# A change to a kernel

A Trainium2 kernel in raw Bass. Each change is traced through the code before it is run; then its result is given, and at the end why.

## The inputs

From the reference program:

~~~python
kernel_name = 'mk_vit_tower_d1_tok_img512_r4_8607b3'
~~~

The reference program's inputs, by name, type and shape:

~~~text
x: float32 [128, 3, 64, 64]
L0_tok_w: float32 [128, 768]
L0_tok_b: float32 [128]
L0_attn_qkv_w: float32 [384, 128]
L0_attn_proj_w: float32 [128, 128]
L0_attn_proj_b: float32 [128]
L0_ffn_router_w: float32 [128, 8]
L0_ffn_router_b: float32 [8]
L0_ffn_Wi: float32 [8, 128, 512]
L0_ffn_Wh: float32 [8, 128, 512]
L0_ffn_b: float32 [8, 512]
L0_ffn_Wo: float32 [8, 128, 128]
L0_ffn_bo: float32 [8, 128]
~~~

## The kernel

This version passes the check below. Parts that the changes do not touch are left out, as marked.

~~~python
from contextlib import ExitStack
import concourse.bass as bass
from concourse import mybir
ALU = mybir.AluOpType
ACT = mybir.ActivationFunctionType
AX_X = mybir.AxisListType.X
F32 = mybir.dt.float32
F16 = mybir.dt.float16
I32 = mybir.dt.int32
P = 128
IMAGES = 128
PATCHES = 16
TOKENS = IMAGES * PATCHES
KCH = 6
DH = 16
EXPERTS, TOPK = 8, 2
GATES = 4 * P
ROW_TILES = 4
SUPER = ROW_TILES * P
NSUPER = TOKENS // SUPER
TILES = NSUPER * ROW_TILES
STREAMS = 2
ROUNDS = NSUPER // STREAMS
# ... lines 24 to 26 left out
BIG = 3.0e38
TINY = 2.0 ** -100
W_TOP = 1024.0
# ... lines 30 to 35 stand in the diff
BODIES = IMAGES // UNROLL
C_IDENT = 0
C_BAND = 128
# ... lines 39 to 41 left out
def vit_moe_lstm_kernel(nc, patches, tok_w, tok_b, qkv_w, proj_w, proj_b, router_w, router_b,
                        w_in, w_hid, gate_b, w_out, out_b, consts, out):
    with ExitStack() as ctx:
        def sb(name, shape, dt=F32):
            return ctx.enter_context(nc.sbuf_tensor(name, shape, dt))
        def sem(name):
            return ctx.enter_context(nc.semaphore(name))
        quads = [ctx.enter_context(nc.psum_tensor(f"quad{z}", [P, 4, 512], F32)) for z in range(2)]
        gate_bank = [[quads[0][:, 2 * g + par, :] for par in range(2)] for g in range(2)]
        turned = [quads[1][:, g, :] for g in range(2)]
        yT_bank, y_bank = (quads[1][:, 2 + n, 0:P] for n in range(2))
        cst = sb("cst", [P, C_COLS])
        ident = cst[:, C_IDENT:C_IDENT + P]
        tokw = sb("tokw", [P, KCH, P])
        tokb = sb("tokb", [P, 1])
        qkvw = sb("qkvw", [P, 3, P])
        projw = sb("projw", [P, P])
# ... lines 59 to 75 stand in the diff
                 "axT": 2 * SUPER, "oT": SUPER}
        work = sb("work", [P, sum(sizes.values())])
        B = []
        for flat in (work[:, :], mix[:, :, :].rearrange("p e n -> p (e n)")):
            at, one = 0, {}
            for name, size in sizes.items():
# ... lines 82 to 87 left out
            one["ax"] = one["kx"]
            one["kx"] = one["kx"].rearrange("p (h n) -> p h n", h=2)
            B.append(one)
# ... lines 91 to 113 stand in the diff
            q_copied v_copied kx_ready scores_ready split_ready shifted exp_ready p_ready ax_ready axT_ready
            heads_ready oT_ready proj_ready h2_ready xn2_ready xn2_tr xn2T_ready xT_hi xT_lo router_ready ck_tr
            ckT_ready scr_stored m_in c_in gates_ready ifg_ready o_ready prod_ready c_ready tr_ready thc_ready
            h_ready hid_ready low_ready hc_done mixed""".split()
        pair = {n: [sem(f"{n}{z}") for z in range(2)] for n in names}
# ... lines 119 to 122 left out
        def _(sp):
            def load_patches(z, i):
                tokens = bass.ds((i * STREAMS + z) * SUPER, SUPER)
                for chunks, arrived in ((slice(0, KCH // 2), "patches_first"), (slice(KCH // 2, KCH), "patches_in")):
                    sp.dma_start(B[z]["pt"][:, chunks, :], patches_v[:, chunks, tokens]
                                 ).then_inc(pair[arrived][z], 16)
            sp.dma_start(tokw[:, :, :], tok_w.rearrange("(c p) n -> p c n", p=P)).then_inc(S["tok_w_in"], 16)
            load_patches(0, 0)
            sp.dma_start(tokb[:, :], tok_b).then_inc(S["w_small_in"], 16)
            sp.dma_start(cst[:, :], consts).then_inc(S["const_in"], 16)
            load_patches(1, 0)
            sp.dma_start(qkvw[:, :, :], qkv_w.rearrange("p (t n) -> p t n", t=3)).then_inc(S["w_small_in"], 16)
            sp.dma_start(projw[:, :], proj_w).then_inc(S["w_small_in"], 16)
# ... lines 136 to 161 stand in the diff
            def store_tile(t, n):
                sp.wait_ge(S["y_ready"], n)
                sp.sem_inc(S["passed"])
                sp.dma_start(out_v[:, bass.ds(t, 1), :], h2[:, bass.ds(t, 1), :]).then_inc(S["y_out"], 16)
            def store_routing(n):
                z, window = n % STREAMS, slice(n * SUPER, (n + 1) * SUPER)
                sp.wait_ge(pair["ckT_ready"][z], n // STREAMS + 1)
                for scr, src in ((scr_m, maskT[16:32, window]), (scr_c, ckT[0:16, window])):
                    sp.dma_start(scr[bass.ds(n * 32, 32), :, :].rearrange("s k b -> k s b"),
                                 src.rearrange("k (s b) -> k s b", b=PATCHES)).then_inc(pair["scr_stored"][z], 16)
            store_routing(0)
            store_routing(1)
            sp.wait_ge(pair["scr_stored"][0], 32)
            for half in range(2):
                load_masks(half, half)
# ... lines 177 to 180 left out
            for z in range(STREAMS):
                sp.wait_ge(pair["scr_stored"][z], 32 * ROUNDS)
            def steps(j, first, last):
                for u in range(0, UNROLL, 4):
# ... lines 185 to 187 left out
                    sp.wait_ge(S["xm_ready"], s + 2)
                    load_masks(n, 0)
                    sp.wait_ge(S["xm_ready"], s + 4)
                    load_masks(n + 1, 1)
                    sp.wait_ge(pair["hc_done"][1], s + 2 + 2)
                    sp.sem_inc(S["passed"])
                    load_weights(n, 0)
                    sp.wait_ge(pair["hc_done"][1], s + 4 + 2)
                    sp.sem_inc(S["passed"])
# ... lines 197 to 204 left out
            sp.wait_ge(S["y_out"], 16 * BODIES)
        @block.tensor
        def _(pe):
# ... lines 208 to 223 left out
            pe.wait_ge(S["tok_w_in"], 16)
            for z in range(STREAMS):
                embed(z, 0)
            pe.wait_ge(S["w_small_in"], 16 * 6)
            pe.wait_ge(S["const_in"], 16)
            def attention(i, last):
# ... lines 230 to 233 left out
                for z in range(STREAMS):
                    pe.wait_ge(pair["xn_ready"][z], i + 1)
                    turn_rows(z, 2, [B[z]["xn"][:, t, :] for t in range(ROW_TILES)], "xn_tr")
                for z in range(STREAMS):
                    xnT = B[z]["xnT"]
                    pe.wait_ge(pair["xnT_ready"][z], i + 1)
                    pe.matmul(quads[z][:, 0, :], qkvw[:, 0, :], xnT, start=True, stop=True)
                    pe.matmul(quads[z][:, 1, :], qkvw[:, 1, :], xnT, start=True, stop=True)
                    for t in range(ROW_TILES):
                        m = pe.matmul(tiles(z, 3)[t], xnT[:, t * P:(t + 1) * P], qkvw[:, 2, :], start=True, stop=True)
                    m.then_inc(pair["qkv_ready"][z], 1)
                warm_up(1, 2, 1)
                for z in range(STREAMS):
                    qT, kx = B[z]["qT"], B[z]["kx"]
# ... lines 248 to 254 stand in the diff
                                tok = slice(t * P + 32 * j, t * P + 32 * j + 32)
                                m = pe.matmul(quads[z][32 * j:32 * j + 32, c, t * 64:(t + 1) * 64],
                                              qT[32 * c:32 * c + 32, tok], kx[32 * c:32 * c + 32, :, tok],
                                              start=True, stop=True)
                    m.then_inc(pair["scores_ready"][z], 1)
                if not last:
# ... lines 261 to 264 left out
                if last:
                    warm_up(1, 3, KCH)
                else:
                    embed(1, i + 1)
                for z in range(STREAMS):
                    vt, axT = B[z]["vt"], B[z]["axT"].rearrange("p (r q) -> p r q", q=32)
# ... lines 271 to 277 stand in the diff
                                b0 = c * 8 + t * 2
                                m = pe.matmul(quads[z][32 * c:32 * c + 32, j, t * 64:(t + 1) * 64],
# ... lines 280 to 282 left out
                for z in range(STREAMS):
                    pe.wait_ge(pair["oT_ready"][z], i + 1)
                    for t in range(ROW_TILES):
# ... lines 286 to 289 left out
                for z in range(STREAMS):
                    pe.wait_ge(pair["xn2_ready"][z], i + 1)
                    turn_rows(z, 1, [B[z]["xn"][:, t, :] for t in range(ROW_TILES)], "xn2_tr")
                for z in range(STREAMS):
                    pe.wait_ge(pair["xn2T_ready"][z], i + 1)
                    for t in range(ROW_TILES):
# ... lines 296 to 304 stand in the diff
                for t in range(ROW_TILES):
                    m = pe.transpose(tiles(z, bank)[t][0:4 * EXPERTS, :], ck[:, n * ROW_TILES + t, :], ident)
                m.then_inc(pair["ck_tr"][z], 1)
            warm_up(1, 0, 3)
            def gates(g, par):
                return gate_bank[g][par]
            def from_inputs(g, s, par, passes=range(3)):
                pe.wait_ge(S["xm_ready"], s + 1)
                for n in passes:
                    part, w = ((0, IN_HI), (0, IN_LO), (1, IN_HI))[n]
                    for q in range(4):
                        e = 4 * g + q
                        pe.matmul(gates(g, par)[32 * q:32 * q + 32], xm[:, par, part, 32 * e:32 * e + 32],
                                  w16[:, e, w, :], start=n == 0, stop=False)
            def from_hidden(g, s, par, passes=range(3)):
                for n in passes:
                    part, w = ((0, HID_HI), (0, HID_LO), (1, HID_HI))[n]
                    if n == 0:
                        pe.wait_ge(pair["h_ready"][g], s + 1)
                    if n == 2:
                        pe.wait_ge(pair["low_ready"][g], s + 1)
# ... lines 326 to 336 left out
            pe.wait_ge(S["w_ready"], 1)
            pe.wait_ge(S["zeroed"], 1)
            for z in range(STREAMS):
                pe.wait_ge(pair["ckT_ready"][z], ROUNDS)
# ... lines 341 to 343 left out
            def output(t, operands):
                tokens = bass.ds(t * P, P)
                for n in operands:
                    if n == 0:
                        pe.wait_ge(S["yT_ready"], t + 1)
                        for g in range(2):
                            pe.wait_ge(pair["mixed"][g], t * UNROLL + (UNROLL + 1))
# ... lines 351 to 360 left out
            def steps(j, first, last):
                for u in range(UNROLL):
                    s, par = j * UNROLL + u, u % 2
# ... lines 364 to 384 left out
            output(BODIES - 1, range(EXPERTS + 1))
            turn_output(BODIES - 1)
        @block.scalar
        def _(act):
            def copy(z, i, after, dst, bank, ready):
                act.wait_ge(pair[after][z], i + 1)
                act.activation(dst, quads[z][:, bank, :], ACT.Copy).then_inc(pair[ready][z], 1)
            def own_head(z, dst, src, n, scale=C_OWN):
                return act.activation(dst, src, ACT.Identity, scale=cst[:, scale + n:scale + n + 1])
            act.wait_ge(S["w_small_in"], 16 * 6)
            act.wait_ge(S["const_in"], 16)
            def embedding(z, i):
                act.wait_ge(pair["embedded"][z], i + 1)
                act.activation(B[z]["hT"], quads[z][:, 0, :], ACT.Identity, bias=tokb[:, 0:1]
# ... lines 399 to 404 stand in the diff
                for z in range(STREAMS):
                    copy(z, i, "xn_tr", B[z]["xnT"], 2, "xnT_ready")
                for z in range(STREAMS):
                    act.wait_ge(pair["qkv_ready"][z], i + 1)
                    own_head(z, B[z]["kx"][:, 0, :], quads[z][:, 1, :], 0)
                    own_head(z, B[z]["kx"][:, 1, :], quads[z][:, 1, :], 1).then_inc(pair["kx_ready"][z], 1)
                for z in range(STREAMS):
                    act.wait_ge(pair["scores_ready"][z], i + 1)
                    s_all = quads[z][:, :, 0:256].rearrange("p c (r i k) -> p c r i k", i=2, k=PATCHES)
                    for n, dst in enumerate(("s_b", "s_e")):
# ... lines 415 to 426 stand in the diff
                        ins = own_head(z, B[z]["ax"].rearrange("p (r k) -> p r k", k=32)
# ... lines 428 to 433 stand in the diff
                    act.wait_ge(pair["h2_ready"][z], i + 1)
                    act.activation(h2[:, bass.ds((i * STREAMS + z) * ROW_TILES, ROW_TILES), :], B[z]["h1"], ACT.Copy)
                for z in range(STREAMS):
                    copy(z, i, "xn2_tr", B[z]["xnT"], 1, "xn2T_ready")
# ... lines 438 to 452 stand in the diff
                    act.wait_ge(pair["gates_ready"][g], s + 1)
                act.activation(gt[:, g, gates], gate_bank[g][par][:, gates], ACT.Tanh, scale=unscale[:, g:g + 1]
                               ).then_inc(pair[ready][g], 1)
            def cell_tanh(g, s):
                act.wait_ge(pair["tr_ready"][g], s + 1)
                act.activation(thc[:, g, :], turned[g][:, P:2 * P], ACT.Tanh, scale=0.5
                               ).then_inc(pair["thc_ready"][g], 1)
            IFG, O = slice(0, 3 * P), slice(3 * P, 4 * P)
            act.wait_ge(S["w_ready"], 1)
            gate_tanh(0, 0, 0, IFG, "ifg_ready")
            def copy_output(t):
                act.wait_ge(S["yT_psum"], t + 1)
                act.activation(yT, yT_bank, ACT.Copy).then_inc(S["yT_ready"], 1)
            def steps(j, first, last):
                for u in range(UNROLL):
                    s, par = j * UNROLL + u, u % 2
# ... lines 469 to 471 left out
                    gate_tanh(1, s, par, IFG, "ifg_ready")
                    cell_tanh(0, s)
                    gate_tanh(1, s, par, O, "o_ready")
                    cell_tanh(1, s)
                    if not (last and u == UNROLL - 1):
                        gate_tanh(0, s + 1, 1 - par, IFG, "ifg_ready")
            steps(0, True, False)
            with act.Fori(1, BODIES - 1) as j:
# ... lines 480 to 482 left out
        @block.vector
        def _(dve):
# ... lines 485 to 508 stand in the diff
                    if before[z] is not None:
                        done, per_round, n = before[z]
# ... lines 511 to 513 left out
                    ins = op(z)
                    if ready is not None:
                        before[z] = (pair[ready][z], times[0], times[1])
                        ins.then_inc(pair[ready][z], 1)
                    else:
                        count[0] += 1
                        before[z] = (S["dve_done"], LINKS, count[0])
                        ins.then_inc(S["dve_done"], 1)
                def both(op, after=None, times=(1, 1), ready=None):
                    for z in range(STREAMS):
                        one(z, op, after, times, ready)
                def joint(op, waits=True):
# ... lines 526 to 530 left out
                    op().then_inc(S["dve_done"], 1)
                def tt(out, a, b, op):
                    return dve.tensor_tensor(out, a, b, op)
# ... lines 534 to 541 left out
                def layernorm(src, after, ready, src_op=None):
                    for z in range(STREAMS):
# ... lines 544 to 548 left out
                        for t in range(ROW_TILES):
                            count[0] += 1
                            dve.bn_stats(bn[:, z, t, :], B[z][src][:, t, :]).then_inc(S["dve_done"], 1)
# ... lines 552 to 563 left out
                    for _ in range(NEWTON):
                        joint(lambda: stt(t, y, -0.5, y, ALU.mult, ALU.mult))
                        joint(lambda: tt(t, t, var, ALU.mult))
                        joint(lambda: stt(y, t, 1.5, y, ALU.add, ALU.mult))
                    dve.wait_ge(S["dve_done"], i * LINKS + count[0])
                    for z in range(STREAMS):
                        for t in range(ROW_TILES):
                            ins = ts(B[z]["xn"][:, t, :], B[z][src][:, t, :], st[:, z, 0, t:t + 1],
                                     st[:, z, 4, t:t + 1], ALU.subtract, ALU.mult)
                        ins.then_inc(pair[ready][z], 1)
                        before[z] = (pair[ready][z], 1, 1)
                def keys(a):
                    return a.rearrange("p (r k) -> p r k", k=PATCHES)
                def per_row(z, n):
                    return small(z, n, 32).unsqueeze(2).to_broadcast([P, 32, PATCHES])
                def own_col(n):
                    return cst[:, C_OWN + n:C_OWN + n + 1]
# ... lines 581 to 590 stand in the diff
                    one(z, lambda z: tt(keys(B[z]["s_b"]), keys(B[z]["s_a"]), band, ALU.add))
                    one(z, lambda z: dve.tensor_reduce(small(z, 0, 32), keys(B[z]["s_b"]), AX_X, ALU.max))
                    one(z, lambda z: tt(keys(B[z]["s_b"]), keys(B[z]["s_b"]), per_row(z, 0), ALU.subtract),
                        None, (2, w + 1), "shifted")
                for z in range(STREAMS):
                    one(z, lambda z: tt(B[z]["s_a"], B[z]["s_b"], B[z]["s_e"], ALU.add), "split_ready")
                    shift(z, 0)
                for w in range(2):
                    both(lambda z: dve.tensor_reduce(small(z, 1, 32), keys(B[z]["s_e"]), AX_X, ALU.add),
                         "exp_ready", (2, w + 1))
# ... lines 601 to 614 stand in the diff
                for z in range(STREAMS):
                    dve.wait_ge(pair["heads_ready"][z], i + 1)
                    for j in range(4):
                        heads, own = parts(z, j)
                        count[0] += 1
                        ts(own, heads[:, :, 0, :], own_col(4), None, ALU.mult).then_inc(S["dve_done"], 1)
                    for j in range(4):
                        heads, own = parts(z, j)
                        dve.wait_ge(S["dve_done"], i * LINKS + (count[0] - 3 + j))
                        ins = stt(own, heads[:, :, 1, :], own_col(5), own, ALU.mult, ALU.add)
                    ins.then_inc(pair["oT_ready"][z], 1)
# ... lines 626 to 645 stand in the diff
                ins.then_inc(S["routed"], 1)
                dve.wait_ge(S["routed"], chained[0])
            def cols(n):
# ... lines 649 to 663 stand in the diff
            for k, hot in enumerate((FIRST, SECOND)):
                chain(dve.tensor_copy(choice(k, 16), lg[:, hot]))
            dve.wait_ge(S["gexp_ready"], 1)
            chain(dve.tensor_scalar(rt[:, 3, :], rt[:, 7, :], 1.0, None, ALU.add))
            chain(dve.reciprocal(rt[:, 4, :], rt[:, 3, :]))
            chain(dve.tensor_tensor(rt[:, 5, :], rt[:, 7, :], rt[:, 4, :], ALU.mult))
            for k, hot in enumerate((FIRST, SECOND)):
                chain(dve.scalar_tensor_tensor(out=choice(k, 0), in0=lg[:, hot], scalar=0.5, in1=cols(4 + k),
                                               op0=ALU.mult, op1=ALU.mult))
# ... lines 673 to 693 stand in the diff
                                         in0=gt[:, g, 0:2 * P].rearrange("p (a u) -> p a u", u=P), scalar=1.0,
                                         in1=gt[:, g, 2 * P:].rearrange("p (a u) -> p a u", a=2)[:, :, 0:P],
                                         op0=ALU.add, op1=ALU.mult).then_inc(pair["prod_ready"][g], 1)
            def cell(g, s):
                dve.wait_ge(pair["prod_ready"][g], s + 1)
                dve.scalar_tensor_tensor(out=gt[:, g, 4 * P:5 * P], in0=prod[:, g, P:], scalar=0.5,
                                         in1=prod[:, g, 0:P], op0=ALU.mult, op1=ALU.add
                                         ).then_inc(pair["c_ready"][g], 1)
            def cols(g):
                return slice(g * HALF, (g + 1) * HALF)
            def hidden_high(g, s, par):
                dve.wait_ge(pair["thc_ready"][g], s + 1)
                dve.scalar_tensor_tensor(out=h16[:, par, 0, cols(g)], in0=turned[g][:, 0:P], scalar=1.0,
                                         in1=thc[:, g, :], op0=ALU.add, op1=ALU.mult
                                         ).then_inc(pair["h_ready"][g], 1)
            def hidden_low(g, s, par):
                dve.wait_ge(pair["hc_done"][g], s + 1)
                dve.scalar_tensor_tensor(out=hs[:, par, cols(g)], in0=turned[g][:, 0:P], scalar=1.0,
                                         in1=thc[:, g, :], op0=ALU.add, op1=ALU.mult
                                         ).then_inc(pair["hid_ready"][g], 1)
                dve.wait_ge(pair["h_ready"][g], s + 2)
                dve.wait_ge(pair["hid_ready"][g], s + 1)
                dve.tensor_tensor(h16[:, par, 1, cols(g)], hs[:, par, cols(g)], h16[:, par, 0, cols(g)],
# ... lines 717 to 729 stand in the diff
            cell(0, 0)
            def add_output(t):
                dve.wait_ge(S["y_psum"], t + 1)
                row = h2[:, bass.ds(t, 1), :]
                dve.tensor_tensor(row, y_bank.unsqueeze(1), row, ALU.add).then_inc(S["y_ready"], 1)
            def steps(j, first, last):
                for u in range(UNROLL):
                    s, par = j * UNROLL + u, u % 2
                    if u < UNROLL - 2 or not last:
                        n = u // 2 + 1
                        masked_input(s + 2, par, n % 2, par, j * (16 * UNROLL // 4) + (n // 2 + 1) * 16)
                    products(1, s)
                    hidden_high(0, s, par)
                    cell(1, s)
                    hidden_low(0, s, par)
                    hidden_high(1, s, par)
                    hidden_low(1, s, par)
                    if not (last and u == UNROLL - 1):
                        products(0, s + 1)
                        cell(0, s + 1)
                if not first:
                    add_output(j - 1)
            steps(0, True, False)
            with dve.Fori(1, BODIES - 1) as j:
                steps(j, False, False)
            steps(BODIES - 1, False, True)
            add_output(BODIES - 1)
# ... lines 757 to 805 stand in the diff
                    pool.wait_ge(pair["c_in"][half], count)
                pool.wait_ge(pair["hid_ready"][g], s + 1)
                pool.wait_ge(pair["mixed"][g], s + 1)
                pool.tensor_tensor(hc[:, cols], hs[:, par, cols],
                                   cst_s[:, half, in_half * SEQ + g * HALF:in_half * SEQ + (g + 1) * HALF],
                                   ALU.mult).then_inc(pair["hc_done"][g], 1)
                pool.wait_ge(pair["hc_done"][g], s + 1 + 2)
                by_choice = hc[:, cols].rearrange("p (e k b) -> p e k b", k=2, b=PATCHES)
                pool.tensor_tensor(mix[:, 4 * g:4 * g + 4, bass.ds(s * PATCHES, PATCHES)], by_choice[:, :, 0, :],
                                   by_choice[:, :, 1, :], ALU.add).then_inc(pair["mixed"][g], 1)
            def steps(j, last):
                for u in range(UNROLL):
                    s, par = j * UNROLL + u, u % 2
# ... lines 819 to 836 left out
    for n, scale in enumerate((DH ** -0.5, 1.0, 0.5)):
# ... lines 838 to 870 left out
~~~

## The check

Each version is built for the chip and then run in the instruction-level simulator with its race detector on. The run must end, and the outputs must be finite and agree with the reference within bounds. A version can fail by a data race, a semaphore race, a deadlock, NaN or inf, wrong values, a read of memory that it has not written, or a refusal by the build. The simulator fills memory that was never written with NaN and refuses most reads of bytes that still belong to an earlier tile.

## Change 1, to the kernel above

~~~diff
--- before.py
+++ after.py
@@ -30,6 +30,7 @@
 EXPONENT = 0x7F800000
 TWICE_BIAS = float(254 << 23)
 IN_HI, IN_LO, HID_HI, HID_LO = range(4)
+BIAS_ROW = P - 1
 SEQ = EXPERTS * TOPK * PATCHES
 HALF = SEQ // 2
 UNROLL = P // PATCHES
@@ -59,17 +60,16 @@
         projb = sb("projb", [P, P])
         rw_sb = sb("rw_sb", [P, EXPERTS])
         rb_sb = sb("rb_sb", [P, EXPERTS])
+        w32 = sb("w32", [P, EXPERTS, 2, GATES])
         w16 = sb("w16", [P, EXPERTS, 4, GATES], F16)
-        stage = sb("stage", [P, 3, GATES])
-        scl = sb("scl", [P, 10])
+        scl = sb("scl", [P, 6, EXPERTS])
+        tops = sb("tops", [P, EXPERTS])
         unscale8 = sb("unscale8", [P, EXPERTS])
         unscale = sb("unscale", [P, 2])
         wo = sb("wo", [P, EXPERTS, P])
         bo2 = sb("bo2", [2 * EXPERTS, P])
         h2 = sb("h2", [P, TILES, P])
         xT = sb("xT", [P, 2, TOKENS], F16)
-        maskT = sb("maskT", [2 * SEQ // PATCHES, TOKENS], F16)
-        ckT = sb("ckT", [2 * SEQ // PATCHES, TOKENS])
         mix = sb("mix", [P, EXPERTS, TOKENS])
         sizes = {"pt": KCH * SUPER, "hT": SUPER, "h1": SUPER, "xn": SUPER, "xnT": SUPER, "qT": SUPER,
                  "kx": 2 * SUPER, "vt": SUPER, "s_a": SUPER, "s_b": SUPER, "s_e": SUPER, "s_p": SUPER,
@@ -91,23 +91,28 @@
         st = sb("st", [P, STREAMS, 8, 32])
         sti = sb("sti", [P, STREAMS, ROW_TILES], I32)
         bn = sb("bn", [P, STREAMS, ROW_TILES, 6])
-        lg = sb("lg", [P, 6, TILES, EXPERTS])
+        logits = sb("logits", [P, TILES, EXPERTS])
         rt = sb("rt", [P, 8, TILES])
-        ck = sb("ck", [P, TILES, 4 * EXPERTS])
         xm = sb("xm", [P, 2, 2, SEQ], F16)
         h16 = sb("h16", [P, 2, 2, SEQ], F16)
-        hs = sb("hs", [P, 2, SEQ])
-        thc = sb("thc", [P, 2, P])
         hc = sb("hc", [P, SEQ])
-        mst = sb("mst", [P, 2, 2 * SEQ], F16)
+        base = mix[:, :, :].rearrange("p e n -> p (e n)")[:, sum(sizes.values()):sum(sizes.values()) + EXPERTS * GATES]
+        base = base.rearrange("p (e n) -> p e n", e=EXPERTS)
         gt = work[:, 0:12 * P].rearrange("p (g n) -> p g n", g=2)
         prod = work[:, 12 * P:16 * P].rearrange("p (g n) -> p g n", g=2)
         cst_s = work[:, 16 * P:16 * P + 4 * SEQ].rearrange("p (h n) -> p h n", h=2)
         yT = work[:, 24 * P:25 * P]
+        hs = work[:, 25 * P:25 * P + 2 * SEQ].rearrange("p (a n) -> p a n", a=2)
+        thc = work[:, 29 * P:31 * P].rearrange("p (g n) -> p g n", g=2)
+        mst = work[:, 31 * P:35 * P].bitcast(F16).rearrange("p (h n) -> p h n", h=2)
+        ck = work[:, 35 * P:39 * P].rearrange("p (t n) -> p t n", t=TILES)
+        ckT = work[0:2 * SEQ // PATCHES, 39 * P:55 * P]
+        maskT = work[0:2 * SEQ // PATCHES, 55 * P:63 * P].bitcast(F16)
+        lg = work[:, 63 * P:68 * P].rearrange("p (n t e) -> p n t e", n=5, t=TILES)
         scr_c = nc.dram_tensor("scr_c", [IMAGES, 16, PATCHES], F32).ap()
         scr_m = nc.dram_tensor("scr_m", [IMAGES, 16, PATCHES], F16).ap()
-        names = """const_in tok_w_in w_small_in w_out_in stage_in stage_free diff_ready top_ready top_done
-            prep_done ones_ready w_ready passed dve_done routed gap_ready gexp_ready ck_ready zeroed xT_ready
+        names = """const_in tok_w_in w_small_in w_out_in w_in_in w_hid_in bias_in diff_ready
+            base_ready cell_ready top_done tops_ready power_ready scale_ready high_ready prep_done ones_ready w_ready passed dve_done routed gap_ready gexp_ready ck_ready zeroed xT_ready
             xm_ready yT_psum yT_ready y_psum y_ready y_out""".split()
         S = {n: sem(n) for n in names}
         names = """patches_in patches_first embedded hT_ready h1_tr h1_ready xn_ready xn_tr xnT_ready qkv_ready
@@ -136,26 +141,19 @@
             sp.dma_start(projb[:, :], proj_b.partition_broadcast(P)).then_inc(S["w_small_in"], 16)
             sp.dma_start(rw_sb[:, :], router_w).then_inc(S["w_small_in"], 16)
             sp.dma_start(rb_sb[:, :], router_b.partition_broadcast(P)).then_inc(S["w_small_in"], 16)
-            def load_expert(e):
-                for dst, src in ((stage[1:P, 0, :], w_in[bass.ds(e, 1), 1:P, :]),
-                                 (stage[0:1, 0, :], gate_b[bass.ds(e, 1), :].unsqueeze(1)),
-                                 (stage[:, 1, :], w_hid[bass.ds(e, 1), :, :])):
-                    sp.dma_start(dst, src.rearrange("e p n -> (e p) n")).then_inc(S["stage_in"], 16)
-                sp.dma_start(stage[1:P, 2, :], w_in[bass.ds(e, 1), 0, :].rearrange("e n -> (e n)")
-                             .partition_broadcast(P - 1)).then_inc(S["stage_in"], 16)
-            load_expert(0)
-            sp.dma_start(wo[:, :, :], w_out.rearrange("e p n -> p e n")).then_inc(S["w_out_in"], 16)
-            sp.dma_start(bo2[:, :], out_b).then_inc(S["w_out_in"], 16)
             for z in range(STREAMS):
                 sp.wait_ge(pair["embedded"][z], 1)
                 load_patches(z, 1)
-            with sp.Fori(0, EXPERTS - 1) as e:
-                sp.wait_ge(S["stage_free"], e + 1)
-                sp.sem_inc(S["passed"])
-                load_expert(e + 1)
+            sp.dma_start(w32[:, :, 0, :], w_in.rearrange("e p n -> p e n")).then_inc(S["w_in_in"], 16)
+            sp.dma_start(base, w_in[:, BIAS_ROW, :].partition_broadcast(P)).then_inc(S["w_in_in"], 16)
+            sp.dma_start(w32[:, :, 1, :], w_hid.rearrange("e p n -> p e n")).then_inc(S["w_hid_in"], 16)
+            sp.dma_start(wo[:, :, :], w_out.rearrange("e p n -> p e n")).then_inc(S["w_out_in"], 16)
+            sp.dma_start(bo2[:, :], out_b).then_inc(S["w_out_in"], 16)
+            sp.wait_ge(S["diff_ready"], EXPERTS)
+            sp.dma_start(w32[BIAS_ROW:P, :, 0, :], gate_b.unsqueeze(0)).then_inc(S["bias_in"], 16)
             def load_masks(n, half):
                 src = scr_m[bass.ds(2 * n, 2), :, :].rearrange("s k b -> (s k b)")
-                sp.dma_start(mst[1:P, half, :], src.partition_broadcast(P - 1)).then_inc(pair["m_in"][half], 16)
+                sp.dma_start(mst[:, half, :], src.partition_broadcast(P)).then_inc(pair["m_in"][half], 16)
             def load_weights(n, half):
                 src = scr_c[bass.ds(2 * n, 2), :, :].rearrange("s k b -> (s k b)")
                 sp.dma_start(cst_s[:, half, :], src.partition_broadcast(P)).then_inc(pair["c_in"][half], 16)
@@ -248,7 +246,6 @@
                     pe.wait_ge(pair["q_copied"][z], i + 1)
                     pe.wait_ge(pair["v_copied"][z], i + 1)
                     pe.wait_ge(pair["kx_ready"][z], i + 1)
-                    pe.sem_inc(S["passed"])
                     for t in range(ROW_TILES):
                         for c in range(4):
                             for j in range(4):
@@ -271,7 +268,6 @@
                     if not last:
                         pe.wait_ge(pair["hT_ready"][z], i + 2)
                     pe.wait_ge(pair["axT_ready"][z], i + 1)
-                    pe.sem_inc(S["passed"])
                     for t in range(ROW_TILES):
                         for j in range(4):
                             for c in range(4):
@@ -296,9 +292,8 @@
                         m = pe.matmul(quads[z][:, 2, t * EXPERTS:(t + 1) * EXPERTS],
                                       B[z]["xnT"][:, t * P:(t + 1) * P], rw_sb[:, :], start=True, stop=True)
                     m.then_inc(pair["router_ready"][z], 1)
-            with pe.Fori(0, ROUNDS - 1) as i:
-                attention(i, False)
-            attention(ROUNDS - 1, True)
+            for i in range(ROUNDS):
+                attention(i, i == ROUNDS - 1)
             pe.wait_ge(S["ck_ready"], 1)
             for n in range(NSUPER):
                 z, bank = n % STREAMS, 2 + n // STREAMS
@@ -399,6 +394,11 @@
                                ).then_inc(pair["hT_ready"][z], 1)
             for z in range(STREAMS):
                 embedding(z, 0)
+            def weights_high(first, count):
+                act.wait_ge(S["scale_ready"], 1)
+                for e in range(first, first + count):
+                    act.activation(w16[:, e, 0::2, :], w32[:, e, :, :], ACT.Identity, scale=scl[:, 4, e:e + 1]
+                                   ).then_inc(S["high_ready"], 1)
             def attention(i, last):
                 for z in range(STREAMS):
                     copy(z, i, "h1_tr", B[z]["h1_f"], 1, "h1_ready")
@@ -415,12 +415,16 @@
                         ins = own_head(z, B[z][dst].rearrange("p (c r k) -> p c r k", c=4, k=PATCHES),
                                        s_all[:, :, :, n, :], n + 2)
                     ins.then_inc(pair["split_ready"][z], 1)
+                if last:
+                    weights_high(0, 2)
                 for w in range(2):
                     for z in range(STREAMS):
                         act.wait_ge(pair["shifted"][z], i * 2 + (w + 1))
                         act.activation(B[z]["s_e"], B[z]["s_b"], ACT.Exp).then_inc(pair["exp_ready"][z], 1)
                     if w == 0 and not last:
                         embedding(0, i + 1)
+                    if last:
+                        weights_high(2 + 2 * w, 2)
                 for z in range(STREAMS):
                     act.wait_ge(pair["p_ready"][z], i + 1)
                     for n in range(2):
@@ -428,6 +432,8 @@
                                        [:, :, n * PATCHES:(n + 1) * PATCHES],
                                        B[z]["s_p"].rearrange("p (r k) -> p r k", k=PATCHES), n + 2)
                     ins.then_inc(pair["ax_ready"][z], 1)
+                if last:
+                    weights_high(6, 2)
                 if not last:
                     embedding(1, i + 1)
                 for z in range(STREAMS):
@@ -438,15 +444,14 @@
                     act.wait_ge(pair["xn2T_ready"][z], i + 1)
                     act.activation(xT[:, 0, bass.ds((i * STREAMS + z) * SUPER, SUPER)], B[z]["xnT"], ACT.Copy
                                    ).then_inc(pair["xT_hi"][z], 1)
-            with act.Fori(0, ROUNDS - 1) as i:
-                attention(i, False)
-            attention(ROUNDS - 1, True)
+            for i in range(ROUNDS):
+                attention(i, i == ROUNDS - 1)
             act.wait_ge(S["gap_ready"], 1)
             act.activation(rt[:, 7, :], rt[:, 6, :], ACT.Exp).then_inc(S["gexp_ready"], 1)
             for n in range(NSUPER):
                 z, bank, window = n % STREAMS, 2 + n // STREAMS, slice(n * SUPER, (n + 1) * SUPER)
                 act.wait_ge(pair["ck_tr"][z], n // STREAMS + 1)
-                act.activation(maskT[0:32, window], quads[z][0:32, bank, :], ACT.Copy)
+                act.activation(maskT[0:32, window], quads[z][0:32, bank, :], ACT.Copy, scale=2.0)
                 act.activation(ckT[:, window], quads[z][0:32, bank, :], ACT.Copy).then_inc(pair["ckT_ready"][z], 1)
             def gate_tanh(g, s, par, gates, ready):
                 if ready == "ifg_ready":
@@ -485,24 +490,23 @@
             LINKS = 86
             dve.wait_ge(S["const_in"], 16)
             dve.wait_ge(S["w_small_in"], 16 * 6)
-            def weights_top(e):
-                dve.wait_ge(S["diff_ready"], e + 1)
-                power, minus_inverse, top = (scl[:, n:n + 1] for n in (0, 1, 8))
-                chain = (lambda: dve.tensor_reduce(top, stage[:, 0:2, :].rearrange("p a n -> p (a n)"), AX_X, ALU.max,
-                                                   apply_absolute_value=True),
-                         lambda: dve.tensor_scalar(top, top, TINY, None, ALU.max),
-                         lambda: dve.tensor_scalar(power.bitcast(I32), top.bitcast(I32), EXPONENT, None,
-                                                   ALU.bitwise_and),
-                         lambda: dve.tensor_scalar(top.bitcast(I32), power.bitcast(I32), -1.0, TWICE_BIAS,
-                                                   ALU.mult, ALU.add),
-                         lambda: dve.tensor_scalar(minus_inverse, top, -1.0, None, ALU.mult))
-                for m, op in enumerate(chain):
-                    if m < len(chain) - 1:
-                        op().then_inc(S["top_done"], 1)
-                        dve.wait_ge(S["top_done"], e * (len(chain) - 1) + (m + 1))
-                    else:
-                        op().then_inc(S["top_ready"], 1)
-            TOPS = 4
+            def weights_top(first, count):
+                dve.wait_ge(S["cell_ready"], EXPERTS)
+                for e in range(first, first + count):
+                    dve.tensor_reduce(tops[:, e:e + 1], w32[:, e, :, :].rearrange("p a n -> p (a n)"), AX_X, ALU.max,
+                                      apply_absolute_value=True).then_inc(S["tops_ready"], 1)
+            def weights_power():
+                dve.wait_ge(S["tops_ready"], EXPERTS)
+                power, minus_inverse, inverse = (scl[:, n, :] for n in (0, 1, 5))
+                dve.tensor_scalar(tops[:, :], tops[:, :], TINY, None, ALU.max).then_inc(S["top_done"], 1)
+                dve.wait_ge(S["top_done"], 1)
+                dve.tensor_scalar(power.bitcast(I32), tops[:, :].bitcast(I32), EXPONENT, None,
+                                  ALU.bitwise_and).then_inc(S["top_done"], 1)
+                dve.wait_ge(S["top_done"], 2)
+                dve.tensor_scalar(inverse.bitcast(I32), power.bitcast(I32), -1.0, TWICE_BIAS,
+                                  ALU.mult, ALU.add).then_inc(S["top_done"], 1)
+                dve.wait_ge(S["top_done"], 3)
+                dve.tensor_scalar(minus_inverse, inverse, -1.0, None, ALU.mult).then_inc(S["power_ready"], 1)
             def attention(i, last):
                 count, before = [0], [None, None]
                 def one(z, op, after=None, times=(1, 1), ready=None):
@@ -581,10 +585,12 @@
                 layernorm("h1", "h1_ready", "xn_ready")
                 both(lambda z: tt(B[z]["h1"], B[z]["h1"], projb[:, :].unsqueeze(1).to_broadcast([P, ROW_TILES, P]),
                                   ALU.add))
+                if last:
+                    weights_top(6, 2)
+                    weights_power()
                 for z in range(STREAMS):
                     one(z, lambda z: dve.tensor_copy(B[z]["qT"], quads[z][:, 0, :]), "qkv_ready", ready="q_copied")
                     one(z, lambda z: dve.tensor_copy(B[z]["vt_f"], quads[z][:, 3, :]), ready="v_copied")
-                weights_top(i * TOPS + 1)
                 def shift(z, w):
                     band = cst[:, C_BAND + w * PATCHES:C_BAND + (w + 1) * PATCHES] \
                         .unsqueeze(1).to_broadcast([P, 32, PATCHES])
@@ -601,14 +607,13 @@
                     both(lambda z: dve.reciprocal(small(z, 2, 32), small(z, 1, 32)))
                     dst = "s_p" if w == 0 else "s_e"
                     both(lambda z: tt(keys(B[z][dst]), keys(B[z]["s_e"]), per_row(z, 2), ALU.mult))
-                    if w == 0 and not last:
-                        weights_top(i * TOPS + 2)
                     if w == 0:
                         for z in range(STREAMS):
                             shift(z, 1)
                 both(lambda z: tt(B[z]["s_p"], B[z]["s_p"], B[z]["s_e"], ALU.add), ready="p_ready")
                 both(lambda z: dve.transpose(B[z]["axT"], B[z]["ax"]), "ax_ready", ready="axT_ready")
-                weights_top(i * TOPS + (2 if last else 3))
+                if not last:
+                    weights_top(0, 3)
                 def parts(z, j):
                     return (quads[z][:, j, 0:256].rearrange("p (t h q) -> p t h q", t=4, h=2),
                             B[z]["oT"].rearrange("p (t j q) -> p t j q", t=4, j=4)[:, :, j, :])
@@ -626,20 +631,19 @@
                     before[z] = (pair["oT_ready"][z], 1, 1)
                 layernorm("h1", "proj_ready", "xn2_ready",
                           lambda z: tt(B[z]["h1_f"], B[z]["h1_f"], quads[z][:, 0, :], ALU.add))
-                weights_top(i * TOPS + (3 if last else 4))
-                for_all = lambda z: bass.ds((i * STREAMS + z) * SUPER, SUPER)
+                if not last:
+                    weights_top(3, 3)
+                for_all = lambda z: slice((i * STREAMS + z) * SUPER, (i * STREAMS + z + 1) * SUPER)
                 both(lambda z: tt(xT[:, 1, for_all(z)], B[z]["xnT"], xT[:, 0, for_all(z)], ALU.subtract), "xT_hi",
                      ready="xT_lo")
-                both(lambda z: tt(lg[:, LOGITS, bass.ds((i * STREAMS + z) * ROW_TILES, ROW_TILES)],
+                both(lambda z: tt(logits[:, bass.ds((i * STREAMS + z) * ROW_TILES, ROW_TILES)],
                                   quads[z][:, 2, 0:32].rearrange("p (t e) -> p t e", e=EXPERTS),
                                   rb_sb[:, :].unsqueeze(1).to_broadcast([P, ROW_TILES, EXPERTS]), ALU.add),
                      "router_ready")
                 assert last or count[0] == LINKS, count[0]
-            LOGITS, SCORE, FIRST, SECOND, REST, EQUAL = range(6)
-            weights_top(0)
-            with dve.Fori(0, ROUNDS - 1) as i:
-                attention(i, False)
-            attention(ROUNDS - 1, True)
+            SCORE, FIRST, SECOND, REST, EQUAL = range(5)
+            for i in range(ROUNDS):
+                attention(i, i == ROUNDS - 1)
             chained = [0]
             def chain(ins):
                 chained[0] += 1
@@ -649,15 +653,15 @@
                 return rt[:, n, :].unsqueeze(2).to_broadcast([P, TILES, EXPERTS])
             rank = cst[:, C_RANK:C_RANK + EXPERTS].unsqueeze(1).to_broadcast([P, TILES, EXPERTS])
             dve.wait_ge(S["dve_done"], ROUNDS * LINKS)
-            for n, (src, hot) in enumerate(((LOGITS, FIRST), (REST, SECOND))):
-                chain(dve.tensor_reduce(rt[:, n, :], lg[:, src], AX_X, ALU.max))
-                chain(dve.tensor_tensor(lg[:, EQUAL], lg[:, src], cols(n), ALU.is_equal))
+            for n, (src, hot) in enumerate(((logits[:, :, :], FIRST), (lg[:, REST], SECOND))):
+                chain(dve.tensor_reduce(rt[:, n, :], src, AX_X, ALU.max))
+                chain(dve.tensor_tensor(lg[:, EQUAL], src, cols(n), ALU.is_equal))
                 chain(dve.tensor_tensor(lg[:, SCORE], lg[:, EQUAL], rank, ALU.mult))
                 chain(dve.tensor_reduce(rt[:, 2, :], lg[:, SCORE], AX_X, ALU.max))
                 chain(dve.tensor_tensor(lg[:, hot], lg[:, SCORE], cols(2), ALU.is_equal))
                 if n == 0:
                     chain(dve.scalar_tensor_tensor(out=lg[:, REST], in0=lg[:, FIRST], scalar=-BIG,
-                                                   in1=lg[:, LOGITS], op0=ALU.mult, op1=ALU.add))
+                                                   in1=logits[:, :, :], op0=ALU.mult, op1=ALU.add))
             dve.tensor_tensor(rt[:, 6, :], rt[:, 1, :], rt[:, 0, :], ALU.subtract).then_inc(S["gap_ready"], 1)
             def choice(k, rows):
                 return ck[:, :, rows:rows + 16].rearrange("p t (e k) -> p t e k", k=2)[:, :, :, k]
@@ -673,21 +677,12 @@
             dve.sem_inc(S["ck_ready"])
             for z in range(STREAMS):
                 dve.wait_ge(pair["xT_lo"][z], ROUNDS)
-            dve.memset(xT[0:1, 0, :], 1.0).then_inc(S["xT_ready"], 1)
-            dve.memset(xT[0:1, 1, :], 0.0).then_inc(S["xT_ready"], 1)
             dve.memset(gt[:, :, 4 * P:], 0.0).then_inc(S["zeroed"], 1)
-            dve.memset(h16[:, :, 0, 0:HALF], 0.0).then_inc(pair["h_ready"][0], 1)
-            dve.memset(h16[:, :, 0, HALF:], 0.0).then_inc(pair["h_ready"][1], 1)
-            for g in range(2):
-                dve.memset(h16[:, :, 1, g * HALF:(g + 1) * HALF], 0.0).then_inc(pair["low_ready"][g], 1)
             dve.memset(prod[:, 0, 0:P], 0.0).then_inc(S["y_ready"], 1)
             dve.memset(yT, 0.0).then_inc(S["yT_ready"], 1)
             dve.wait_ge(S["zeroed"], 1)
             dve.wait_ge(S["y_ready"], 1)
             dve.wait_ge(S["yT_ready"], 1)
-            for g in range(2):
-                dve.wait_ge(pair["h_ready"][g], 1)
-                dve.wait_ge(pair["low_ready"][g], 1)
             def products(g, s):
                 dve.wait_ge(pair["ifg_ready"][g], s + 1)
                 dve.scalar_tensor_tensor(out=prod[:, g, :].rearrange("p (a u) -> p a u", u=P),
@@ -717,13 +712,14 @@
                                   ALU.subtract).then_inc(pair["low_ready"][g], 1)
             def masked_input(s, par, half, in_half, count):
                 dve.wait_ge(pair["m_in"][half], count)
-                x_s = xT[:, :, bass.ds(s * PATCHES, PATCHES)].unsqueeze(2).to_broadcast([P, 2, 16, PATCHES])
-                m_s = mst[:, half, in_half * SEQ:(in_half + 1) * SEQ].unsqueeze(1).to_broadcast([P, 2, SEQ])
-                dve.tensor_tensor(xm[:, par, :, :].rearrange("p a (k b) -> p a k b", b=PATCHES), x_s,
-                                   m_s.rearrange("p a (k b) -> p a k b", b=PATCHES), ALU.mult
-                                   ).then_inc(S["xm_ready"], 1)
-            dve.wait_ge(S["xT_ready"], 2)
-            dve.wait_ge(S["ones_ready"], 5)
+                x_s = xT[0:BIAS_ROW, :, bass.ds(s * PATCHES, PATCHES)].unsqueeze(2).to_broadcast(
+                    [BIAS_ROW, 2, 16, PATCHES])
+                m_s = mst[0:BIAS_ROW, half, in_half * SEQ:(in_half + 1) * SEQ].unsqueeze(1).to_broadcast(
+                    [BIAS_ROW, 2, SEQ])
+                dve.tensor_tensor(xm[0:BIAS_ROW, par, :, :].rearrange("p a (k b) -> p a k b", b=PATCHES), x_s,
+                                  m_s.rearrange("p a (k b) -> p a k b", b=PATCHES), ALU.mult
+                                  ).then_inc(S["xm_ready"], 1)
+            dve.wait_ge(S["ones_ready"], 4)
             masked_input(0, 0, 0, 0, 16)
             masked_input(1, 1, 0, 1, 16)
             products(0, 0)
@@ -757,49 +753,47 @@
         @block.gpsimd
         def _(pool):
             for g in range(2):
-                pool.memset(hs[:, g, :], 0.0).then_inc(pair["hc_done"][g], 2)
                 pool.memset(hc[:, g * HALF:(g + 1) * HALF], 0.0).then_inc(pair["mixed"][g], 1)
-            pool.memset(mst[0:1, :, :], 1.0).then_inc(S["ones_ready"], 1)
-            pool.memset(scl[:, 7:8], 1.0 / W_TOP).then_inc(S["ones_ready"], 1)
-            pool.memset(scl[:, 6:7], -W_TOP).then_inc(S["ones_ready"], 1)
-            pool.memset(stage[0:1, 2, :], 0.0).then_inc(S["ones_ready"], 1)
-            pool.memset(scl[:, 9:10], 0.0).then_inc(S["ones_ready"], 1)
-            pool.wait_ge(S["ones_ready"], 5)
-            STEPS = 9
-            with pool.Fori(0, EXPERTS) as e:
-                count = [0]
-                def step(ins):
-                    count[0] += 1
-                    ins.then_inc(S["prep_done"], 1)
-                    pool.wait_ge(S["prep_done"], e * STEPS + count[0])
-                    pool.sem_inc(S["passed"])
-                pool.wait_ge(S["stage_in"], (e + 1) * 64)
-                pool.sem_inc(S["passed"])
-                both, top = stage[:, 0:2, :], [scl[:, n:n + 1] for n in range(8)]
-                zero2 = scl[:, 9:10].unsqueeze(2).to_broadcast([P, 2, GATES])
-                step(pool.tensor_tensor(stage[:, 0, :], stage[:, 0, :], stage[:, 2, :], ALU.subtract))
-                pool.sem_inc(S["diff_ready"])
-                pool.wait_ge(S["top_ready"], e + 1)
-                pool.sem_inc(S["passed"])
-                step(pool.partition_all_reduce(scl[:, 2:4], scl[:, 0:2], P, bass.bass_isa.ReduceOp.max))
-                step(pool.tensor_tensor(unscale8[:, bass.ds(e, 1)], top[2], top[7], ALU.mult))
-                step(pool.tensor_tensor(top[5], top[6], top[3], ALU.mult))
-                step(pool.tensor_scalar(stage[:, 0, :], stage[:, 0, :], top[5], 0.5, ALU.mult, ALU.mult))
-                step(pool.tensor_scalar(stage[:, 1, :], stage[:, 1, :], top[5], 0.25, ALU.mult, ALU.mult))
-                cell_gate = stage[:, 0:2, 2 * P:3 * P]
-                step(pool.tensor_scalar(cell_gate, cell_gate, 2.0, None, ALU.mult))
-                high, low = (w16[:, bass.ds(e, 1), n::2, :].rearrange("p e a n -> p (e a) n") for n in range(2))
-                step(pool.tensor_tensor(high, both, zero2, ALU.add))
-                step(pool.tensor_tensor(low, both, high, ALU.subtract))
-                pool.sem_inc(S["stage_free"])
-                assert count[0] == STEPS
+                pool.sem_inc(pair["hc_done"][g], 2)
+                pool.memset(h16[:, :, 0, g * HALF:(g + 1) * HALF], 0.0).then_inc(pair["h_ready"][g], 1)
+                pool.memset(h16[:, :, 1, g * HALF:(g + 1) * HALF], 0.0).then_inc(pair["low_ready"][g], 1)
+            for par in range(2):
+                pool.memset(xm[3 * P // 4:, par, 0, :], 2.0).then_inc(S["ones_ready"], 1)
+                pool.memset(xm[3 * P // 4:, par, 1, :], 0.0).then_inc(S["ones_ready"], 1)
+            pool.wait_ge(S["w_in_in"], 32)
+            for e in range(EXPERTS):
+                pool.tensor_tensor(w32[:, e, 0, :], w32[:, e, 0, :], base[:, e, :], ALU.subtract
+                                   ).then_inc(S["diff_ready"], 1)
+            pool.wait_ge(S["diff_ready"], EXPERTS)
+            pool.wait_ge(S["bias_in"], 16)
+            pool.wait_ge(S["w_hid_in"], 16)
+            for e in range(EXPERTS):
+                cell_gate = w32[:, e, :, 2 * P:3 * P]
+                pool.tensor_scalar(cell_gate, cell_gate, 2.0, None, ALU.mult).then_inc(S["cell_ready"], 1)
+            pool.wait_ge(S["w_out_in"], 32)
+            pool.tensor_scalar(bo2[:, :], bo2[:, :], 2.0, None, ALU.mult).then_inc(S["ones_ready"], 1)
+            pool.wait_ge(S["power_ready"], 1)
+            pool.partition_all_reduce(scl[:, 2:4, :].rearrange("p a e -> p (a e)"),
+                                      scl[:, 0:2, :].rearrange("p a e -> p (a e)"), P, bass.bass_isa.ReduceOp.max
+                                      ).then_inc(S["prep_done"], 1)
+            pool.wait_ge(S["prep_done"], 1)
+            pool.tensor_scalar(scl[:, 4, :], scl[:, 3, :], -W_TOP, None, ALU.mult).then_inc(S["scale_ready"], 1)
+            pool.tensor_scalar(unscale8[:, :], scl[:, 2, :], 0.25 / W_TOP, None, ALU.mult).then_inc(S["prep_done"], 1)
+            pool.wait_ge(S["prep_done"], 2)
             for e in range(EXPERTS):
                 q = slice(32 * (e % 4), 32 * (e % 4) + 32)
                 pool.tensor_copy(unscale[q, e // 4:e // 4 + 1], unscale8[q, e:e + 1]).then_inc(S["ones_ready"], 1)
-            pool.wait_ge(S["w_out_in"], 32)
-            pool.tensor_scalar(bo2[:, :], bo2[:, :], 2.0, None, ALU.mult).then_inc(S["ones_ready"], 1)
-            pool.wait_ge(S["ones_ready"], 5 + EXPERTS + 1)
-            pool.memset(scl[:, 0:1], 0.0).then_inc(S["w_ready"], 1)
+            pool.wait_ge(S["scale_ready"], 1)
+            for e in range(EXPERTS):
+                pool.wait_ge(S["high_ready"], e + 1)
+                pool.scalar_tensor_tensor(out=w16[:, e, 1::2, :], in0=w32[:, e, :, :], scalar=scl[:, 4, e:e + 1],
+                                          in1=w16[:, e, 0::2, :], op0=ALU.mult, op1=ALU.subtract
+                                          ).then_inc(S["prep_done"], 1)
+            for g in range(2):
+                pool.wait_ge(pair["mixed"][g], 1)
+            pool.wait_ge(S["ones_ready"], 4 + 1 + EXPERTS)
+            pool.wait_ge(S["prep_done"], 2 + EXPERTS)
+            pool.sem_inc(S["w_ready"])
             def weighted_state(g, s, par, half, in_half, count):
                 cols = slice(g * HALF, (g + 1) * HALF)
                 if g == 0:
~~~

### Trace

1. The diff, hunk by hunk.
 - Constants: BIAS_ROW = 127.
 - Buffers: `stage` goes; `w32` [128,8,2,512] F32 (32 KiB per partition), `scl` [P,6,8] and `tops` are new; `maskT` and `ckT` leave their own tensors.
 - Views: `base` is a slice of `mix` after the stream-1 buffers; `hs`, `thc`, `mst`, `ck`, `ckT`, `maskT`, `lg` become slices of `work`; `logits` is new.
 - SP: weights load whole, the bias row later; `load_masks` covers 128 partitions.
 - PE: two `sem_inc(S["passed"])` go, and the loop is unrolled.
 - ACT: `weights_high` is added; maskT copies with scale 2.0.
 - DVE: `weights_top` and `weights_power`, `logits`, memsets dropped, `masked_input` on 127 partitions.
 - Pool: new preparation.

2. Space. Removed per partition: stage 6144, maskT 4096, ckT 8192, lg 6*16*8*4 = 3072, ck 16*32*4 = 2048, hs 2048, thc 1024, mst 2*512*2 = 2048, scl 40; about 28.7 KB. Added: w32 32768, scl 192, tops 32, logits 512; 33504. Net growth is 4792 bytes. The total, from printed tensors: cst about 1 KiB (width hidden); tokw 3072; tokb 4; qkvw 1536; projw 512; projb 512; rw_sb and rb_sb 64; w32 32768; w16 8*4*512*2 = 32768; wo 4096; bo2 512; h2 8192; xT 8192; mix 8*2048*4 = 65536. For work the printed sizes are pt 3072, hT, h1, xn, xnT, qT 2560, kx 1024, vt, s_a, s_b, s_e, s_p 2560, axT 1024, oT 512: 10752 words, provided no unprinted entry (ax aliases kx), so 43008 bytes. The small ones are st 2048, bn 768, lg gone, rt 512, xm and h16 2048 each, hc 1024. The sum is near 207,500 plus cst. Usable is about 208 KiB.

3. That sum in bytes: 3072+4+1536+512+512+64 = 5700; +32768+32768 = 71236; scl, tops, unscale8, unscale 192+32+32+8 = 71500; wo 4096, bo2 512, h2 8192, xT 8192: 92492; mix 65536: 158028; work 43008: 201036; st, sti, bn 2048+32+768: 203884; logits 512, rt 512, xm 2048, h16 2048, hc 1024: 210028. Step 2's estimate was low. cst holds ident 128, band 32, own and rank columns, at least 128+32+6+8 = 174 words = 696: about 210,724. About 2 KiB remain under about 212,800. Short tensors may be padded, at most about 32 bytes each; it fits.

4. The views. `base` starts at word 10752 and takes 4096: 14848 of 16384 in `mix`; it fits. In `work`, gt 0–12P, prod 12P–16P, cst_s 16P plus 4*256 = 1024 = 8P to 24P, yT to 25P, hs 512 = 4P to 29P, thc to 31P, mst 4P words = 1024 F16 = 2*512 to 35P, ck 16*32 = 512 to 39P, ckT 2048 = 16P to 55P, maskT 8P words = 2048 F16 to 63P, lg 5*128 = 640 = 5P to 68P. 68P = 8704 under 10752. No two overlap.

5. Does any of these views get written while stream 0 still uses `work`? Stream-0 word map: pt 0–24P, hT 24P–28P, h1 –32P, xn –36P, xnT –40P, qT –44P, kx –52P, vt –56P, s_a –60P, s_b –64P, s_e –68P, s_p –72P. ck occupies xn and xnT; lg occupies s_b and s_e; ckT xnT, qT, kx, vt; maskT vt, s_a, s_b; hs hT and h1; thc h1; mst h1 and xn.
 lg is first written by DVE after `dve.wait_ge(S["dve_done"], ROUNDS * LINKS)`, and s_b is written by DVE; s_e is written by ACT exp and read by DVE, whose waits cover exp. s_b is read by ACT exp, whose exp_ready DVE waits on. This closes.

6. ck over xn (35P–36P) and xnT (36P–39P). xn is read by PE turn_rows; xnT is read by PE router matmuls and by ACT copying `xT[:, 0, ...]`, and by DVE for xT_lo. DVE waited for router_ready and xT_hi in the last round, and PE transposes of xn precede xn2_tr, then xn2T_ready. The last DVE reads of xnT signal xT_lo, while ck is written by DVE; the wait for `pair["xT_lo"][z]` stands later, after the ck writes. Is the DVE read of xnT followed by completion before ck? `both(... logits ...)` comes after with `before[z] = (pair["xT_lo"][z],1,1)`, so `one` probably waits for the predecessor when `after` is given or not (lines 511–513 left out, but the before tuple exists for this). Then a dve_done wait covers logits. This closes on those lines.

7. ckT and maskT, written by ACT after ck_tr, itself after ck_ready. `dve.sem_inc(S["ck_ready"])` follows the chain, each with a `routed` wait. All DVE work is thus finished. Other users of 39P–63P: qT and kx read by PE, earlier on PE's queue with scores_ready, consumed by ACT; vt read by PE for heads; s_a by DVE, s_b by DVE and ACT. PE completion is seen through heads_ready. Pool reads none. maskT reads its input scaled by 2.0; it has 32 partitions of which [16:32] is stored.

8. mst, 31P–35P, is written by an SP DMA after scr_stored, thus after ckT_ready. h1 is read by ACT to h2: `act.activation(h2..., B[z]["h1"], ACT.Copy)`, earlier on ACT's queue; ACT is strict FIFO, and its later ckT writes carry ckT_ready; same-engine completion order is then inferred, as in step 5. xn is read by PE only. This closes. hs, 25P–29P, first write is `hidden_low` on DVE, late; its old memset is gone. Who reads hs before? Pool after hid_ready. hc_done is preset by `pool.sem_inc(pair["hc_done"][g], 2)`. hidden_low waits hc_done s+1: for s=0 value 2. Fine. Previously the memset gave 2 too.

9. gt, prod, cst_s overlay pt as before. `dve.memset(gt ...)` is unchanged. PE's embed reads pt long before.

10. `base` inside `mix`. The DMA writes words 10752–14848 at start; Pool reads, then `mix` is rewritten by the scan's Pool adds, with diff_ready waited on Pool. For PE reads of mix, mixed orders. B[1] ends at 10752. Closes.

11. SP order. `w32[:, :, 0, :]` load, `base` from `w_in[:, 127, :]` broadcast: [128,8,512]. w_in's row 127 is the reference row; patches' features route: x rows 0..126, bias row 127. With a one-hot constraint (sum over features) w minus last row would need... Before, row 0 was subtracted, since the post-layernorm x sums to 0; row 127 serves equally. Row 127 after subtraction is zero, then replaced by gate_b. xm row 127 must be the ones: xm[96:,par,0,:] = 2.0, part 1 = 0. The old value: masks were 1.0 in row 0 times xT 1.0, giving 1.0. Scaling now: mask doubled, so x enters as 2x and bias as 2; the scale is W_TOP*inverse for everything with no 0.5 and 0.25. Old: stage 0 times 0.5, hidden 0.25. New: both times 1, inputs doubled: ratio input 2*1 vs hidden 1 = 4*(0.5):4*(0.25). Unscale 0.25/W_TOP against the old 1/W_TOP. Consistent. The cell gate doubles in both.

12. Does masked_input overwrite row 127? It writes [0:127]; Pool memset rows 96–127; DVE waits ones_ready 4 before. ones_ready is incremented by four memsets, then bo2, then eight copies, all on Pool. Can the wait for 4 be met by bo2's increment or by copies before a memset has completed? Bo2 comes after waits on DMAs and after Pool's wait on its own `diff_ready`, whose increments sit on instructions issued after the memsets. On Pool, issue order is not completion between cores, though per-instruction completion is for all eight cores and each core runs FIFO, so instruction N finishes on each core before N+1; increments therefore arrive in order. The same holds for `wait_ge(ones_ready, 13)`. The race detector treats these `ones_ready` increments, all on Pool's memsets, bo2 and copies, as ordered.
 BIAS_ROW:P at partition 127 is written by DMA: partition start is unrestricted. Memset at 3P//4 = 96 is quadrant-aligned, 32 partitions.

13. bias DMA: `gate_b.unsqueeze(0)` [1,8,512] into w32[127:128,:,0,:]. SP waits diff_ready 8. Pool's cell gate waits bias_in, w_hid_in. cell_ready EXPERTS precedes DVE. A DMA write after Pool's write: ordered. w_hid_in one DMA.

14. weights_top: abs-max reduce over [128,1024]. Removed waits: `diff_ready`. tops -> weights_power waits tops_ready 8. In attention(0): (0,3),(3,3); in the last: (6,2). All before power. Deadlock check: DVE round 0's weights_top waits cell_ready, Pool waits on w_in, diff, bias. SP: `sp.wait_ge(pair["embedded"][z],1)` PE early. No cycle. ACT `weights_high(0,2)` waits scale_ready, from Pool after power_ready, from DVE early in the last round, before shift. In ACT it stands after split_ready of the last round. DVE's power waits nothing of ACT afterwards. Pool also waits `w_out_in` 32, met. Fine.

15. scl planes: power 0, minus_inverse 1, reduced 2 and 3, scale 4, inverse 5. partition_all_reduce over [128,16], in contiguous pairs. max of power = largest power; max of minus_inverse = -(smallest inverse). Inverse bits 254<<23 minus the power's: fp32 internals, both multiples of 2^23, exact. scale = -inverse * -W_TOP = positive. unscale = power*0.25/W_TOP. fp16 top: values under 2*1024. Good.

16. high: ACT Identity with scale pointer scl[:,4,e] reading w32 [P,2,512] to w16[:, e, 0::2]: planes 0 (IN_HI) and 2 (HID_HI). low: Pool `scalar_tensor_tensor`, planes 1, 3: w32*scale - high. Does Pool have this instruction? The Trainium skill does not say; elementwise work with pointer scalar runs there, and `tensor_scalar` on Pool with a pointer was used before. The scl[:, 4, :] read waits scale_ready. Old Pool steps avoided stt, using separate `tensor_scalar` then subtract, which is a mild doubt about Pool legality.

17. w_ready: `pool.sem_inc(S["w_ready"])` after waits; ACT and PE wait w_ready. high writes by ACT are waited by Pool (high_ready). Pool's h16 memsets raise h_ready[g], low_ready[g]; DVE no longer waits h_ready 1 before hidden_high writes h16[0]; hidden_high(0,0) writes par 0 after thc_ready, after gates by PE that waited h_ready 1. `dve.wait_ge(pair["h_ready"][g], s + 2)` in hidden_low counts Pool 1 plus DVE. Could a second engine's increments meet the wait of 1? DVE's comes only after PE's use and ACT's w_ready wait, following Pool's memset (ones_ready wait after them in order). For group 1, thc_ready[1] likewise follows. low_ready[g]: from_hidden waits s+1; DVE's increment to 2 follows h_ready s+2. Ordering of Pool's memset of h16 low for par 0/1 against DVE's write: through PE waits. The Pool waits before w_ready name mixed and ones_ready; h16's memsets lie between these in Pool order.

18. Passed incs removed in PE: `passed` only follows waits inside loops. In the unrolled PE and ACT loops indices are Python ints; `bass.ds(int)` is legal, `for_all` is a slice. `hidden_high` etc. unchanged. xT_ready keeps its name though unused; base_ready too. `stage_in` leaves the names; its users are removed. Removed memset of xT row 0: row 0 now is real data.

19. DVE LINKS: `count[0] == LINKS` for the non-last round; weights_top does not touch count, before or now. `wait_ge(dve_done, ROUNDS*LINKS)` is unaffected.

20. `tops` low-precision or shapes: `logits[:, bass.ds(..)]` leaves three dims, matching. `wait y_ready`, prod unchanged. bo2 doubled before: same factor. mst DMA row 0 is now written too.

21. Weighing. No overlap or scale breaks on the printed lines. The riskiest new access is `ck`/`mst` over stream-0's xn, xnT and h1, closed by the waits on router_ready, xT_lo and ckT_ready; the small residual is Pool's `scalar_tensor_tensor` and SBUF space with about 2 KiB spare. The forecast is a pass.

Verdict before the run: it passes the check (chance of passing: 66 in 100).

### Result

The version was refused by the build.

~~~text
ValueError: I-4285: Engine Pool is invalid for TensorScalarPtr instruction. Must be DVE. A scalar_tensor_tensor runs only on the Vector engine (DVE), and the compiler refuses the program. Use nc.vector.scalar_tensor_tensor
  line 862, in kernel: vit_moe_lstm_kernel(nc, *args)
  line 753, in vit_moe_lstm_kernel: @block.gpsimd
  line 789, in _: pool.scalar_tensor_tensor(out=w16[:, e, 1::2, :], in0=w32[:, e, :, :], scalar=scl[:, 4, e:e + 1],
~~~

## Why change 1 failed

Another version passed the same check. Against the failing version (the hunks that bear on the fault; one other is left out):

~~~diff
--- before.py
+++ after.py
@@ -112,7 +112,7 @@
         scr_c = nc.dram_tensor("scr_c", [IMAGES, 16, PATCHES], F32).ap()
         scr_m = nc.dram_tensor("scr_m", [IMAGES, 16, PATCHES], F16).ap()
         names = """const_in tok_w_in w_small_in w_out_in w_in_in w_hid_in bias_in diff_ready
-            base_ready cell_ready top_done tops_ready power_ready scale_ready high_ready prep_done ones_ready w_ready passed dve_done routed gap_ready gexp_ready ck_ready zeroed xT_ready
+            base_ready cell_ready top_done tops_ready power_ready scale_ready scaled high_ready prep_done ones_ready w_ready passed dve_done routed gap_ready gexp_ready ck_ready zeroed xT_ready
             xm_ready yT_psum yT_ready y_psum y_ready y_out""".split()
         S = {n: sem(n) for n in names}
         names = """patches_in patches_first embedded hT_ready h1_tr h1_ready xn_ready xn_tr xnT_ready qkv_ready
@@ -395,9 +395,9 @@
             for z in range(STREAMS):
                 embedding(z, 0)
             def weights_high(first, count):
-                act.wait_ge(S["scale_ready"], 1)
                 for e in range(first, first + count):
-                    act.activation(w16[:, e, 0::2, :], w32[:, e, :, :], ACT.Identity, scale=scl[:, 4, e:e + 1]
+                    act.wait_ge(S["scaled"], e + 1)
+                    act.activation(w16[:, e, 0::2, :], w32[:, e, :, :], ACT.Copy
                                    ).then_inc(S["high_ready"], 1)
             def attention(i, last):
                 for z in range(STREAMS):
@@ -782,13 +782,17 @@
             pool.wait_ge(S["prep_done"], 2)
             for e in range(EXPERTS):
                 q = slice(32 * (e % 4), 32 * (e % 4) + 32)
+                pool.wait_ge(S["ones_ready"], 4 + 1 + e)
                 pool.tensor_copy(unscale[q, e // 4:e // 4 + 1], unscale8[q, e:e + 1]).then_inc(S["ones_ready"], 1)
             pool.wait_ge(S["scale_ready"], 1)
+            pool.wait_ge(S["ones_ready"], 4 + 1 + EXPERTS)
+            for e in range(EXPERTS):
+                pool.tensor_scalar(w32[:, e, :, :], w32[:, e, :, :], scl[:, 4, e:e + 1], None, ALU.mult
+                                   ).then_inc(S["scaled"], 1)
             for e in range(EXPERTS):
                 pool.wait_ge(S["high_ready"], e + 1)
-                pool.scalar_tensor_tensor(out=w16[:, e, 1::2, :], in0=w32[:, e, :, :], scalar=scl[:, 4, e:e + 1],
-                                          in1=w16[:, e, 0::2, :], op0=ALU.mult, op1=ALU.subtract
-                                          ).then_inc(S["prep_done"], 1)
+                pool.tensor_tensor(w16[:, e, 1::2, :], w32[:, e, :, :], w16[:, e, 0::2, :], ALU.subtract
+                                   ).then_inc(S["prep_done"], 1)
             for g in range(2):
                 pool.wait_ge(pair["mixed"][g], 1)
             pool.wait_ge(S["ones_ready"], 4 + 1 + EXPERTS)
~~~

The build stops at the line that the traceback names: `pool.scalar_tensor_tensor(out=w16[:, e, 1::2, :], in0=w32[:, e, :, :], scalar=scl[:, 4, e:e + 1], ...)`. The rule comes from the message: a `scalar_tensor_tensor` runs only on the Vector engine, and `Engine Pool is invalid for TensorScalarPtr instruction`. The change put the scaling and the low-part subtraction into one fused instruction on Pool, so the program is refused as soon as that line is traced, whatever its waits are.

The repair divides the work into two Pool forms. `pool.tensor_scalar(w32[:, e, :, :], ..., scl[:, 4, e:e + 1], None, ALU.mult)` scales in place and raises `scaled`; `pool.tensor_tensor(..., ALU.subtract)` then forms the low part. Because `w32` now holds scaled values, ACT uses `ACT.Copy` without a scale and waits `S["scaled"]` at `e + 1`. Both Pool forms stood in the passing kernel before the change, `tensor_scalar` with the pointer `top[5]`. This cures the refusal, since no fused instruction remains on Pool. The repair also adds `ones_ready` waits around the `unscale` copies, and one of its hunks is not printed; the message does not concern these waits.

On a chip. The build refuses this version, so no program exists and nothing reaches a chip.

The trace in hindsight. Step 16 is where the trace went wrong. It quoted the right instruction, asked "Does Pool have this instruction?", answered that the skill does not say, and went on with "a mild doubt". It leaned on `tensor_scalar` with a pointer having run on Pool, which is a different instruction. The printed code held a clue: the old Pool code made its high and low parts with separate `tensor_scalar` and `tensor_tensor` steps, while every other `scalar_tensor_tensor` printed is called on `dve`. Step 21 then left the doubt as a residual instead of ranking it first.

Step 12 infers that the `ones_ready` increments arrive in order, and the skill page supports this: an instruction completes only when all eight cores are done, and each core takes its instructions in order. Its sentence on what the race detector treats as ordered rests on nothing printed. The repair adds `ones_ready` waits around the `unscale` copies; whether this version needs them is not run.

Steps 2 and 3 count `bn` as 768 bytes per partition. Its shape `[P, STREAMS, ROW_TILES, 6]` in F32 gives 2*4*6*4 = 192, so the sum in step 3 is 576 bytes too high. The error is on the safe side and leaves the conclusion of that step as it was.

To carry over. When a change moves arithmetic to Pool, check each new instruction form by name for that engine; a `tensor_scalar` that Pool accepts does not vouch for a `scalar_tensor_tensor`.
